# A change to a kernel

A Trainium2 kernel in raw Bass. Each change is traced through the code before it is run; then its result is given, and at the end why.

## The inputs

From the reference program:

~~~python
kernel_name = 'mk_recurrent_d2_jaxref_r8_6c4351'
~~~

The reference program's inputs, by name, type and shape:

~~~text
L0_attn_x: float32 [16, 512, 128]
L0_attn_x_proj_w: float32 [64, 128]
L0_attn_dt_proj_w: float32 [128, 32]
L0_attn_dt_proj_b: float32 [128]
L0_attn_A_log: float32 [128, 16]
L0_attn_D: float32 [128]
L0_attn_x_proj_b_w: float32 [64, 128]
L0_attn_dt_proj_b_w: float32 [128, 32]
L0_attn_dt_proj_b_b: float32 [128]
L0_attn_A_b_log: float32 [128, 16]
L0_attn_D_b: float32 [128]
L0_ffn_router_w: float32 [128, 8]
L0_ffn_w1: float32 [128, 512]
L0_ffn_b1: float32 [512]
L0_ffn_w2: float32 [512, 128]
L0_ffn_b2: float32 [128]
L1_attn_W_in: float32 [384, 128]
L1_attn_W_zxbcdt: float32 [772, 128]
L1_attn_conv_w: float32 [512, 4]
L1_attn_conv_b: float32 [512]
L1_attn_dt_bias: float32 [4]
L1_attn_A_log: float32 [4]
L1_attn_D_param: float32 [4]
L1_attn_norm_pre_w: float32 [128]
L1_attn_norm_gated_w: float32 [256]
L1_attn_W_out: float32 [128, 256]
L1_ffn_wqkv: float32 [2, 128, 1536]
L1_ffn_q_scale: float32 [2, 64]
L1_ffn_k_scale: float32 [2, 64]
L1_ffn_wo: float32 [2, 512, 128]
L1_ffn_ln_g: float32 [2, 128]
L1_ffn_ln_b: float32 [2, 128]
L1_ffn_w1: float32 [2, 128, 682]
L1_ffn_b1: float32 [2, 682]
L1_ffn_w2: float32 [2, 341, 128]
L1_ffn_b2: float32 [2, 128]
~~~

## The kernel

This version passes the check below. Parts that the changes do not touch are left out, as marked.

~~~python
from contextlib import ExitStack
import numpy as np
import concourse.bass as bass
from concourse import mybir
F32 = mybir.dt.float32
BF16 = mybir.dt.bfloat16
I32 = mybir.dt.int32
ALU = mybir.AluOpType
ACT = mybir.ActivationFunctionType
AX = mybir.AxisListType
NB, T, D = 16, 512, 128
P = 128
NT = T // P
NS, RK = 16, 32
FH = 512
NE = 8
HM, PM, DI = 4, 64, 256
TAPS = 4
HA, DH, INNER = 8, 64, 512
WIN = 64
HID = 341
HT = [(0, 128), (128, 128), (256, HID - 256)]
NL = 2
EPS = 1e-5
MASKED = -1e30
WIDTHS = [("wdelta", 2 * RK), ("wbc", 2 * 96), ("dtw", D), ("dtb", 2), ("Dfb", 2), ("b1", 4), ("b2", 1),
# ... lines 27 to 32 left out
CWIDTHS = [("ident", P), ("tri", P), ("lastrow", P), ("headsum", 2), ("selbase", 32),
           ("mcos", T), ("msin", T)]
TABLES = ("cosq", "sinq", "cosk", "sink")
def offsets(widths):
    at, out = 0, {}
    for name, n in widths:
        out[name] = (at, n)
        at += n
    return out, at
WOFF, WCOLS = offsets(WIDTHS)
COFF, CCOLS = offsets(CWIDTHS)
A_JOBS = ([("xT", "a_xT", 1), ("mean", "a_xn", 1), ("var", "a_ln", 1), ("dlow", "a_dlow", 1),
# ... lines 45 to 49 left out
B_JOBS = ([("ab0", "m_ld", 1)] + [(f"ab{q}", "m_ea", q) for q in range(1, NT)]
# ... lines 51 to 54 left out
NW = T // WIN
HALVES = [(slice(0, 64), 0), (slice(64, P), 1)]
UNITS = [(half, g) for half in range(2) for g in range(HA // 2)]
NU = len(UNITS)
UNIT = 4
LAG_T, LAG_V = 2, 3
UNITS_END = UNIT + NU + LAG_V
# ... lines 62 to 77 left out
CUT = 10
SCAN = 0
A_END = SCAN + 2 * NS - CUT
HEAD = A_END + 1
PRO = HEAD + 8
SCAN1 = PRO + 9
A_SLOTS = SCAN1 + CUT
LAYER = 11
LAYER_SLOTS = UNITS_END + 5
B_END = LAYER + NL * LAYER_SLOTS
B_SLOTS = B_END + 2
DONE = A_SLOTS + B_SLOTS
PACE = [(0, 1), (LAYER, 10), (LAYER + UNITS_END, A_END), (LAYER + LAYER_SLOTS, HEAD + 5), (LAYER + LAYER_SLOTS + 4, PRO),
        (LAYER + LAYER_SLOTS + UNITS_END, SCAN1), (B_SLOTS, A_SLOTS)]
def scan_slot(k):
    return SCAN1 + k if k < CUT else SCAN + k - CUT
OUT = 3
HOME = {f"{name}{k}": k % 2 if name == "B" else 2 for name in "BC" for k in range(2 * NS)}
HOME |= {f"v{l}{at}": OUT for l in range(NL) for at in range(2, NW, 2)}
HOME["G"] = OUT
def home(jobs):
    at, order = [], list(range(3))
    for name, _, _ in jobs:
        b = HOME.get(name, order[0])
        if b != OUT:
            order.remove(b)
            order.append(b)
        at.append(b)
    return at
def pace(slot):
    for (b0, a0), (b1, a1) in zip(PACE, PACE[1:]):
        if b0 <= slot <= b1:
            return a0 + (slot - b0) * (a1 - a0) // (b1 - b0)
PER = dict(load=16, store=16, a_mid=2, a_bch=2, a_bcr=2, a_zabs=2, a_zrel=2, a_top=4, a_h1=4, a_down=4,
           a_dA=2 * NS, a_Cs=2 * NS, a_bx=2 * NS, a_h=2 * NS, a_hc=2 * NS, a_yacc=2 * NS,
           m_xs=4, m_sz=2, m_ea=3, m_ld=4, m_L=4, m_M=4, m_Ce=3, m_xdt=2, m_sttmp=2, m_st=3, m_y2=2, m_y3=2,
           m_ysq=2, t_xs=2, f_xs=2 * NL, f_y=2 * NL, t_v=7 * NL, t_k=4 * NL, t_r=4 * NL, t_rln=4 * NL, t_clip=4 * NL, t_oT=4 * NL,
           f_gl=3 * NL, f_ha=3 * NL)
for _s in ("t_sq", "t_cos", "t_sin", "t_ss", "t_sum", "t_qk", "t_q", "t_max", "t_exp", "t_rinv", "t_P",
           "t_PT", "t_O"):
    PER[_s] = 8 * NL
for _s in ("f_xc", "f_sq", "f_ln", "f_r", "f_xr", "f_hn"):
    PER[_s] = NL
def build(nc, x, wpack, cpack, mask, tables, taps, rowpack, out):
    ctx = ExitStack()
    with ctx:
        def sb(name, shape, dt=F32):
            return ctx.enter_context(nc.sbuf_tensor(name, [P] + shape, dt))
        sems = {}
        def sem(name):
            if name not in sems:
                sems[name] = ctx.enter_context(nc.semaphore(name))
            return sems[name]
        def step(name, i, k=None):
            per = PER.get(name, 1)
            return sem(name), i * per + (per if k is None else k)
        def later(i):
            return not isinstance(i, int) or i > 0
        def before(name, i, k=None):
            per = PER.get(name, 1)
            return sem(name), i * per + ((per if k is None else k) - per)
        banks = [ctx.enter_context(nc.psum_tensor(f"bank{b}", [P, 512], F32)) for b in range(8)]
# ... lines 140 to 142 left out
        def place(ring, job):
            bs, jobs = rings[ring]
            n = [j[0] for j in jobs].index(job)
            b = homes[ring][n]
            return bs[b], b, homes[ring][:n].count(b), homes[ring].count(b)
        def bank(ring, job):
            return place(ring, job)[0]
        def reader(ring, job):
            _, jobs = rings[ring]
            n = [j[0] for j in jobs].index(job)
            same = [m for m in range(len(jobs)) if homes[ring][m] == homes[ring][n]]
            at = same.index(n)
            return jobs[same[at - 1]], at == 0
        def used(ring, job, i):
            return later(i) or not reader(ring, job)[1]
        def vacant(ring, job, i):
            (_, name, k), earlier = reader(ring, job)
            return before(name, i, k) if earlier else step(name, i, k)
        def full(ring, job):
            return sem(f"{ring}bank{place(ring, job)[1]}_full")
        def filled(ring, job, i):
            _, b, k, per = place(ring, job)
            return sem(f"{ring}bank{b}_full"), i * per + k + 1
        W = sb("W", [WCOLS])
        C = sb("C", [CCOLS])
        def w(name, a=0, b=None, rows=slice(0, P)):
            at, n = WOFF[name]
            return W[rows, at + a:at + (n if b is None else b)]
        def c(name, a=0, b=None, rows=slice(0, P)):
            at, n = COFF[name]
            return C[rows, at + a:at + (n if b is None else b)]
# ... lines 174 to 224 left out
        tmp2 = sb("tmp2", [2, T])
        ssq = sb("ssq", [NT, 2, HA])
        rqk = sb("rqk", [NT, 2, HA])
        mx = sb("mx", [2, 4])
        rsum = sb("rsum", [2, 4])
# ... lines 230 to 237 left out
        PT = sb("PT", [2, T])
# ... lines 239 to 257 left out
        def over(ap, n):
            return ap.unsqueeze(2).to_broadcast([ap.shape[0], ap.shape[1], n])
        def each(ap, n):
            return ap.unsqueeze(1).to_broadcast([ap.shape[0], n, ap.shape[1]])
        def wait_alone(e, name, i, k=None):
            per = PER.get(name, 1)
            value = i * per + (per if k is None else k)
            if not isinstance(i, int):
                value = e.snap(value)
            e.wait_ge(sem("setup"), SETUP)
            e.wait_ge(sem(name), value)
        x_v = x.rearrange("b (q p) d -> b p q d", p=P)
        out_v = out.rearrange("b (q p) d -> b p q d", p=P)
        def share(stage):
            at = [next(stage)]
            def upto(slot):
                while at[0] <= slot:
                    at[0] = next(stage, DONE)
            return upto
        def both(stage_a, stage_b):
            a, b = share(stage_a), share(stage_b)
            a(pace(0) - 1)
            for slot in range(B_SLOTS):
                b(slot)
                a(pace(slot + 1) - 1)
        def alone(stage):
            share(stage)(DONE - 1)
        def chain(*stages):
            for stage in stages:
                yield from stage
        def run(e, prologue, scan, head, stage_b, finish):
            def ready(i):
                return chain(prologue(i), scan(i, 0, CUT))
            def body(i):
                return chain(scan(i, CUT, 2 * NS), head(i))
# ... lines 293 to 311 left out
            def prologue(i):
                yield PRO
                if later(i):
                    sp.wait_ge(*before("a_xT", i))
                src = x_v[i] if isinstance(i, int) else x_v[bass.ds(i, 1)].rearrange("b p q d -> (b p) q d")
                sp.dma_start(x_tok[:, :, :], src).then_inc(sem("load"), 16)
            def scan(i, lo, hi):
                yield scan_slot(lo)
            def head(i):
                yield HEAD
            def stage_b(i, ended):
                yield 2
                if ended is not None:
                    finish(ended)
            def finish(i):
                sp.wait_ge(*step("xo", i))
                dst = out_v[i] if isinstance(i, int) else out_v[bass.ds(i, 1)].rearrange("b p q d -> (b p) q d")
                sp.dma_start(dst, xo[:, :].rearrange("p (q d) -> p q d", q=NT)).then_inc(sem("store"), 16)
# ... lines 330 to 382 left out
                def down(m):
                    pe.wait_ge(*step("a_h1", i, m + 1))
                    if m == 0:
                        if later(i):
                            pe.wait_ge(*before("a_y", i))
                    mm(y_acc[:, :], w("w2", m * D, m * D + D), h1[:, m % 2, :], start=(m == 0), stop=(m == 3))\
                        .then_inc(sem("a_down"), 1)
# ... lines 390 to 411 left out
                def accumulate(k):
                    pe.wait_ge(*step("a_hc", i, k + 1))
                    if k == 0:
                        pe.wait_ge(*step("a_fo", i))
                    for q in range(NT):
                        last = mm(y_acc[:, q * P:(q + 1) * P], hc[:, k % 2, q * P:(q + 1) * P], ident,
                                  start=(k == 0 and q == 0), stop=(k == 2 * NS - 1), is_transpose=True,
                                  skip_group_check=True)
                    last.then_inc(sem("a_yacc"), 1)
# ... lines 421 to 442 left out
            def norm_sum(ring, job, i, weights, rhs):
                if used(ring, job, i):
                    pe.wait_ge(*vacant(ring, job, i))
                b = bank(ring, job)
                mm(b[:, :], weights, rhs, start=True, stop=True).then_inc(full(ring, job), 1)
# ... lines 448 to 576 left out
                    def project(s):
                        for kind in ("q", "k"):
                            norm_sum("B", f"{kind}{l}{s}", i, xsh[:, s * P:(s + 1) * P], w(f"w{kind}{l}"))
                        for at in (2 * s + 1, 2 * s + 2):
                            if at < NW:
                                norm_sum("B", f"v{l}{at}", i, xsh[:, (at - 1) * WIN:(at + 1) * WIN], w(f"wv{l}"))
                    def channel_major(s):
                        for kind, name in enumerate(("qt", "kt")):
                            pe.wait_ge(*step("t_qk", i, 8 * l + 2 * s + kind + 1))
                            if used("B", f"{name}{l}{s}", i):
                                pe.wait_ge(*vacant("B", f"{name}{l}{s}", i))
                            b = bank("B", f"{name}{l}{s}")
                            for g in range(4):
                                last = nc.tensor.transpose(b[:, g * P:(g + 1) * P],
                                                           qtok[:, 2 * kind + s % 2, g * P:(g + 1) * P], ident)
                            last.then_inc(full("B", f"{name}{l}{s}"), 1)
# ... lines 593 to 608 left out
                    def turn(n):
                        pe.wait_ge(*step("t_P", i, NU * l + n + 1))
                        if used("B", f"PT{l}_{n}", i):
                            pe.wait_ge(*vacant("B", f"PT{l}_{n}", i))
                        b = bank("B", f"PT{l}_{n}")
                        for wi in range(4):
                            last = nc.tensor.transpose(b[:, wi * P:(wi + 1) * P], Pm[:, n % 3, wi * P:(wi + 1) * P], ident)
                        last.then_inc(full("B", f"PT{l}_{n}"), 1)
# ... lines 617 to 679 left out
            def finish(i):
                pe.wait_ge(*step("x2", i))
                for q in range(NT):
                    last = nc.tensor.transpose(o_acc[:, q * P:(q + 1) * P], x2[:, q * P:(q + 1) * P], ident)
                last.then_inc(sem("xo_full"), 1)
            run(pe, prologue, scan, head, stage_b, finish)
        @block.scalar
        def _(act):
# ... lines 688 to 690 left out
            def tables():
                nc.scalar.preload_act_table_set("natural_log_exp_and_others")
            def shifted(dst, src, name, after, i, k):
                act.wait_ge(*step(after, i, k))
                nc.scalar.copy(dst[0:64, 0:T], src[0:64, :]).then_inc(sem(name), 1)
                nc.scalar.copy(dst[64:P, 1:T + 1], src[64:P, :]).then_inc(sem(name), 1)
            tables()
            f(neg_a[:, :], w("alog"), ACT.Exp).then_inc(sem("expA"), 1)
            f(neg_am[:, :], alog_row, ACT.Exp).then_inc(sem("expA"), 1)
            act.wait_ge(sem("setup"), SETUP)
            def prologue(i):
# ... lines 702 to 715 left out
                b = bank("A", "var")
                f(xsq[:, :], b[:, :], ACT.Ln, bias=col_eps[:, 0:1]).then_inc(sem("a_ln"), 1)
                act.wait_ge(*step("a_ln", i))
                f(rstd[:, :], xsq[:, :], ACT.Exp, scale=-0.5).then_inc(sem("a_rstd"), 1)
                yield PRO + 3
                act.wait_ge(*filled("A", "dlow", i))
# ... lines 722 to 730 left out
                    b = bank("A", f"z{d}")
                    f(ez[:, d, :], b[:, :], ACT.Abs, bias=w("dtb", d, d + 1)).then_inc(sem("a_zabs"), 1)
                    f(zrel[:, d, :], b[:, :], ACT.Relu, bias=w("dtb", d, d + 1)).then_inc(sem("a_zrel"), 1)
                yield PRO + 5
                act.wait_ge(*step("a_zabs", i))
                f(ez[:, :, :], ez[:, :, :], ACT.Exp, scale=-1.0).then_inc(sem("a_ez"), 1)
                act.wait_ge(*step("a_ez", i))
                f(delta[:, :, :], ez[:, :, :], ACT.Ln, bias=col_one[:, 0:1]).then_inc(sem("a_lz"), 1)
                act.wait_ge(*step("a_rd", i))
                f(rt[:, 1], rt[:, 0], ACT.Exp).then_inc(sem("a_re"), 1)
                for m in range(4):
                    yield PRO + 5 + m // 2
                    act.wait_ge(*filled("A", f"up{m}", i))
                    b = bank("A", f"up{m}")
                    if m >= 2:
                        act.wait_ge(*step("a_down", i, m - 1))
                    f(h1[:, m % 2, :], b[:, :], ACT.Gelu_apprx_tanh, bias=w("b1", m, m + 1)).then_inc(sem("a_h1"), 1)
                tables()
                yield PRO + 7
                act.wait_ge(*filled("A", "rbc", i))
                b = bank("A", "rbc")
                nc.scalar.copy(rbc[:, :], b[:, :]).then_inc(sem("a_rbc"), 1)
                yield PRO + 8
                act.wait_ge(*step("a_fo", i))
                f(gate[:, :], fo[:, :], ACT.Silu).then_inc(sem("a_gate"), 1)
                tables()
            def scan(i, lo, hi):
                yield scan_slot(lo)
                if lo == 0:
                    act.wait_ge(*step("a_delta", i))
                for k in range(lo, hi):
                    yield scan_slot(k)
                    if k >= 2:
                        act.wait_ge(*step("a_h", i, k - 1))
                    f(dA[:, k % 2, :], delta[:, k // NS, :], ACT.Exp, scale=neg_a[:, k:k + 1])\
                        .then_inc(sem("a_dA"), 1)
                    act.wait_ge(*filled("A", f"C{k}", i))
                    b = bank("A", f"C{k}")
                    if k >= 2:
                        act.wait_ge(*step("a_hc", i, k - 1))
                    nc.scalar.copy(Cs[:, k % 2, :], b[:, :]).then_inc(sem("a_Cs"), 1)
                if hi == 2 * NS:
                    yield A_END
                    act.wait_ge(*step("a_yacc", i))
                    act.wait_ge(*step("a_gate", i))
                    nc.scalar.copy(ytok[:, :], y_acc[:, :]).then_inc(sem("a_ytok"), 1)
            def head(i):
                yield HEAD
                act.wait_ge(*filled("A", "hmean", i))
                b = bank("A", "hmean")
                f(xsq[:, :], b[:, :], ACT.Square).then_inc(sem("m_xsq"), 1)
                yield HEAD + 1
                act.wait_ge(*filled("A", "hvar", i))
                b = bank("A", "hvar")
                f(xsq[:, :], b[:, :], ACT.Ln, bias=col_eps[:, 0:1]).then_inc(sem("m_ln"), 1)
                act.wait_ge(*step("m_ln", i))
                f(xsq[:, :], xsq[:, :], ACT.Exp, scale=-0.5).then_inc(sem("m_r"), 1)
                yield HEAD + 2
                act.wait_ge(*step("m_q", i))
                f(xc[:, :], mq[:, :], ACT.Square).then_inc(sem("m_qsq"), 1)
                yield HEAD + 3
                act.wait_ge(*filled("A", "mss", i))
                b = bank("A", "mss")
                f(xsq[:, :], b[:, :], ACT.Ln, bias=col_eps[:, 0:1]).then_inc(sem("m_qln"), 1)
                act.wait_ge(*step("m_qln", i))
                f(xsq[:, :], xsq[:, :], ACT.Exp, scale=-0.5).then_inc(sem("m_qr"), 1)
                yield HEAD + 5
                act.wait_ge(*step("m_dtz", i))
                f(dtk[:, 1], dtk[:, 0], ACT.Abs).then_inc(sem("m_dabs"), 1)
                act.wait_ge(*step("m_dabs", i))
                f(dtk[:, 2], dtk[:, 1], ACT.Exp, scale=-1.0).then_inc(sem("m_dez"), 1)
                act.wait_ge(*step("m_dez", i))
                f(dtk[:, 3], dtk[:, 2], ACT.Ln, bias=col_one[:, 0:1]).then_inc(sem("m_dln"), 1)
                yield HEAD + 7
                act.wait_ge(*filled("A", "acl", i))
                b = bank("A", "acl")
                f(etot[:, :], b[:, 0:16], ACT.Exp).then_inc(sem("m_etot"), 1)
                act.wait_ge(*step("m_dlast", i))
                f(decay[:, :], dlast[:, :], ACT.Exp).then_inc(sem("m_decay"), 1)
            def stage_b(i, ended):
                for q in range(NT):
                    yield q // 2
                    act.wait_ge(*step("m_ld", i, q + 1))
                    f(big2[:, q], big2[:, q], ACT.Exp).then_inc(sem("m_L"), 1)
                    if q > 0:
                        act.wait_ge(*filled("B", f"ab{q}", i))
                        b = bank("B", f"ab{q}")
                        f(big1[:, q], b[:, :].rearrange("p (h l) -> p h l", h=HM), ACT.Exp).then_inc(sem("m_ea"), 1)
                yield 2
                if ended is not None:
                    finish(ended)
                act.wait_ge(*step("a_x1", i))
                nc.scalar.copy(x1b[:, :], x1[:, :]).then_inc(sem("m_x1b"), 1)
                for t in range(4):
                    yield 5
                    act.wait_ge(*filled("B", f"cx{t}", i))
                    b = bank("B", f"cx{t}")
                    f(xbc[:, t, :], b[:, :], ACT.Silu, bias=w("convb", t, t + 1)).then_inc(sem("m_xs"), 1)
                for t in range(2):
                    act.wait_ge(*filled("B", f"mz{t}", i))
                    b = bank("B", f"mz{t}")
                    f(sz[:, t, :], b[:, :], ACT.Silu).then_inc(sem("m_sz"), 1)
                tables()
                yield 6
                shifted(xs0, xn2, "t_xs", "m_xn", i, 1)
                act.wait_ge(*filled("B", "bt", i))
                b = bank("B", "bt")
                nc.scalar.copy(btok[:, :, :], b[:, :].rearrange("p (q n) -> p q n", q=NT)).then_inc(sem("m_bt"), 1)
                yield 9
                for g in range(2):
                    act.wait_ge(*step("m_y3", i, g + 1))
                    f(tmp2[:, g, :], y3[:, g, :], ACT.Square).then_inc(sem("m_ysq"), 1)
                yield 10
                act.wait_ge(*filled("B", "yss", i))
                b = bank("B", "yss")
                f(rsB[:, :], b[:, :], ACT.Ln, bias=col_eps[:, 0:1]).then_inc(sem("m_yln"), 1)
                act.wait_ge(*step("m_yln", i))
                f(rsB[:, :], rsB[:, :], ACT.Exp, scale=-0.5).then_inc(sem("m_yr"), 1)
                for l in range(NL):
                    at_l = LAYER + l * LAYER_SLOTS
                    for s in range(UNITS_END):
                        yield at_l + s
                        n = s - UNIT
                        if s < NT:
                            for kind, name in enumerate(("q", "k")):
                                act.wait_ge(*filled("B", f"{name}{l}{s}", i))
                                b = bank("B", f"{name}{l}{s}")
                                if s > 0:
                                    act.wait_ge(*step("t_ss", i, 8 * l + 2 * s - 1 + kind))
                                f(sq[:, kind, :], b[:, :], ACT.Square).then_inc(sem("t_sq"), 1)
                            for at in (2 * s + 1, 2 * s + 2):
                                if at < NW:
                                    act.wait_ge(*filled("B", f"v{l}{at}", i))
                                    b = bank("B", f"v{l}{at}")
                                    nc.scalar.copy(vt[:, at - 1, :], b[:, :]).then_inc(sem("t_v"), 1)
                            act.wait_ge(*step("t_clip", i, 4 * l + s + 1))
                            f(rqk[:, s], ssq[:, s], ACT.Ln).then_inc(sem("t_rln"), 1)
                            act.wait_ge(*step("t_rln", i, 4 * l + s + 1))
                            f(rqk[:, s], rqk[:, s], ACT.Exp, scale=-0.5).then_inc(sem("t_r"), 1)
                        if 2 <= s < 2 + NT:
                            at = s - 2
                            act.wait_ge(*filled("B", f"qt{l}{at}", i))
                            b = bank("B", f"qt{l}{at}")
                            for hh in range(2):
                                r = slice(hh * DH, (hh + 1) * DH)
                                nc.scalar.copy(qbd[r, :, 2 * at:2 * at + 2, hh * WIN:(hh + 1) * WIN],
                                               b[r, :].rearrange("p (g w t) -> p g w t", g=4, w=2)).then_inc(sem("t_q"), 1)
                            act.wait_ge(*filled("B", f"kt{l}{at}", i))
                            b = bank("B", f"kt{l}{at}")
                            nc.scalar.copy(kT[:, :, at * P:(at + 1) * P], b[:, :].rearrange("p (g t) -> p g t", g=4))\
                                .then_inc(sem("t_k"), 1)
                        if LAG_T <= n < NU + LAG_T:
                            k = n - LAG_T
                            act.wait_ge(*filled("B", f"PT{l}_{k}", i))
                            b = bank("B", f"PT{l}_{k}")
                            if k >= 2:
                                act.wait_ge(*step("t_O", i, NU * l + k - 1))
                            nc.scalar.copy(PT[:, k % 2, :], b[:, :]).then_inc(sem("t_PT"), 1)
                        if 0 <= n < NU:
                            act.wait_ge(*step("t_max", i, NU * l + n + 1))
                            if n >= 2:
                                act.wait_ge(*step("t_rinv", i, NU * l + n - 1))
                            if n >= 3:
                                act.wait_ge(*filled("B", f"PT{l}_{n - 3}", i))
                            b = bank("B", f"S{l}_{n}")
                            for wi in range(4):
                                last = f(Pm[:, n % 3, wi * P:(wi + 1) * P], b[:, wi * P:(wi + 1) * P], ACT.Exp,
                                         bias=mx[:, n % 2, wi:wi + 1], accum_out=rsum[:, n % 2, wi:wi + 1])
                            last.then_inc(sem("t_exp"), 1)
                        if LAG_V <= n < NU + LAG_V and (n - LAG_V) % 2 == 1:
                            k = n - LAG_V
                            half, g = UNITS[k]
                            act.wait_ge(*step("t_O", i, NU * l + k + 1))
                            nc.scalar.copy(oT[:, g - 1:g + 1, half * 256:(half + 1) * 256],
                                           o_acc[:, :].rearrange("p (g t) -> p g t", g=2)).then_inc(sem("t_oT"), 1)
                    yield at_l + UNITS_END
                    yield at_l + UNITS_END + 1
                    act.wait_ge(*filled("B", f"lmean{l}", i))
                    b = bank("B", f"lmean{l}")
                    f(tmp2[:, 0, :], b[:, :], ACT.Square).then_inc(sem("f_sq"), 1)
                    yield at_l + UNITS_END + 2
                    act.wait_ge(*filled("B", f"lvar{l}", i))
                    b = bank("B", f"lvar{l}")
                    f(rsB[:, :], b[:, :], ACT.Ln, bias=col_eps[:, 0:1]).then_inc(sem("f_ln"), 1)
                    act.wait_ge(*step("f_ln", i, l + 1))
                    f(rsB[:, :], rsB[:, :], ACT.Exp, scale=-0.5).then_inc(sem("f_r"), 1)
                    yield at_l + UNITS_END + 3
                    for m, (at, n) in enumerate(HT):
                        act.wait_ge(*filled("B", f"fg{l}{m}", i))
                        b = bank("B", f"fg{l}{m}")
                        if m >= 2:
                            act.wait_ge(*step("f_ha", i, 3 * l + m - 1))
                        f(gl[0:n, m % 2, :], b[0:n, :], ACT.Gelu, bias=w(f"fb1_{l}", 3 + m, 4 + m, rows=slice(0, n)))\
                            .then_inc(sem("f_gl"), 1)
                    tables()
                yield B_END
                act.wait_ge(*step("f_y", i))
                f(tmp2[:, 0, :], yB[:, :], ACT.Silu).then_inc(sem("g2"), 1)
                tables()
            def finish(i):
                act.wait_ge(*step("xo_full", i))
                if later(i):
                    act.wait_ge(*before("store", i))
                nc.scalar.copy(xo[:, :], o_acc[:, :]).then_inc(sem("xo"), 1)
            run(act, prologue, scan, head, stage_b, finish)
        @block.vector
        def _(dve):
            v = nc.vector
            steps = [0]
            def done(ins):
                steps[0] += 1
                ins.then_inc(sem("setup"), 1)
                dve.wait_ge(sem("setup"), steps[0])
            done(v.memset(inv128[:, :], 1.0 / D))
            done(v.memset(inv256[:, :], 1.0 / DI))
            done(v.memset(col_eps[:, :], EPS))
            done(v.memset(col_one[:, :], 1.0))
            done(v.memset(hpad[:, :], 0.0))
            done(v.memset(xs0[:, :], 0.0))
            done(v.memset(qbd[:, :, :, :], 0.0))
            dve.wait_ge(sem("consts"), 16)
            dve.wait_ge(sem("weights"), 16)
            dve.wait_ge(sem("taps"), 16)
            dve.wait_ge(sem("tables"), 16 * NL)
            dve.wait_ge(sem("scales"), 16)
            dve.wait_ge(sem("expA"), 2)
            done(v.tensor_copy(ident16[:, :], ident))
            done(v.tensor_tensor(centre[:, :], ident, inv128[:, :], ALU.subtract))
            dve.wait_ge(sem("mask"), 16)
            done(v.tensor_copy(mask16[:, :], Pm[:, :, :].rearrange("p a b -> p (a b)")[:, 0:640]))
            done(v.tensor_copy(sel16[0:96, :], c("selbase", rows=slice(0, 96))))
            done(v.tensor_scalar(neg_a[:, :], neg_a[:, :], -1.0, None, ALU.mult))
            done(v.tensor_scalar(neg_am[:, :], neg_am[:, :], -1.0, None, ALU.mult))
            done(v.tensor_tensor(dsum[:, :], w("Dfb", 0, 1), w("Dfb", 1, 2), ALU.add))
            done(v.tensor_scalar(w("mwz"), w("mwz"), w("npre"), None, ALU.mult))
            done(v.tensor_scalar(w("mwc"), w("mwc"), w("npre"), None, ALU.mult))
            for k in range(TAPS):
                done(v.tensor_tensor(wc_f[:, k, :], w("mwc"), wc_f[:, k, :], ALU.mult))
            done(v.tensor_scalar(w("mwdt"), w("mwdt"), w("npre"), None, ALU.mult))
            for g in range(2):
                done(v.tensor_scalar(wout_f[:, g, :], wout_f[:, g, :], w("ngate", g, g + 1), None, ALU.mult))
            for l in range(NL):
                for n in range(len(TABLES)):
                    at = (l * len(TABLES) + n) * DH
                    done(v.tensor_tensor(rot[:, l, n], rot[:, l, n], each(tmp1[:, 0, at:at + DH], NT), ALU.mult))
            assert steps[0] == SETUP
            def prologue(i):
                yield PRO + 1
                yield PRO + 2
                dve.wait_ge(*step("a_rstd", i))
                b = bank("A", "mean")
                v.tensor_tensor(xn[:, :], b[:, :], rstd[:, :], ALU.mult).then_inc(sem("a_xn"), 1)
                yield PRO + 3
                for d in range(2):
                    dve.wait_ge(*filled("A", f"bc{d}", i))
                    b = bank("A", f"bc{d}")
                    dve.wait_ge(*step("a_bch", i, d + 1))
                    v.tensor_tensor(bcr[0:96, d, :], b[0:96, :], parts[0:96, d, :], ALU.subtract)\
                        .then_inc(sem("a_bcr"), 1)
                dve.wait_ge(*step("a_bcr", i))
                for r in (slice(32, 64), slice(64, 96)):
                    v.tensor_copy(parts[r, :, :], bcr[r, :, :]).then_inc(sem("a_mid"), 1)
                yield PRO + 4
                dve.wait_ge(*filled("A", "router", i))
                b = bank("A", "router")
                lg = b[:, 0:NT * NE].rearrange("p (q e) -> p q e", q=NT)
                v.tensor_reduce(rs[:, 0, :], lg, AX.X, ALU.max).then_inc(sem("a_rmax"), 1)
                dve.wait_ge(*step("a_rmax", i))
                v.tensor_tensor(rt[:, 0], lg, over(rs[:, 0, :], NE), ALU.subtract).then_inc(sem("a_rd"), 1)
# ... lines 1000 to 1054 left out
                    o, a, b = hst[:, k % 2, :], dA[:, k % 2, :], b[:, :]
                    if d:
                        o, a, b = o[:, ::-1], a[:, ::-1], b[:, ::-1]
                    v.tensor_tensor_scan(o, a, b, 0.0, ALU.mult, ALU.add).then_inc(sem("a_h"), 1)
                if hi == 2 * NS:
                    yield A_END
                    dve.wait_ge(*step("a_yback", i))
                    v.scalar_tensor_tensor(out=ys[:, :], in0=xn[:, :], scalar=dsum[:, 0:1], in1=y_acc[:, :],
                                           op0=ALU.mult, op1=ALU.add).then_inc(sem("a_y"), 1)
                    dve.wait_ge(*step("a_y", i))
                    dve.wait_ge(*step("a_gate", i))
                    v.tensor_tensor(ys[:, :], ys[:, :], gate[:, :], ALU.mult).then_inc(sem("a_yg"), 1)
                    dve.wait_ge(*step("a_yg", i))
                    if later(i):
                        dve.wait_ge(*before("m_x1b", i))
                    v.tensor_tensor(x1[:, :], xT[:, :], ys[:, :], ALU.add).then_inc(sem("a_x1"), 1)
            def head(i):
                yield HEAD + 1
                b = bank("A", "hmean")
                dve.wait_ge(*step("m_r", i))
                v.tensor_tensor(xn2[:, :], b[:, :], xsq[:, :], ALU.mult).then_inc(sem("m_xn"), 1)
                yield HEAD + 2
                dve.wait_ge(*filled("A", "mq", i))
                b = bank("A", "mq")
                v.tensor_tensor(xc[:, :], b[:, :], c("mcos"), ALU.mult).then_inc(sem("m_t1"), 1)
                dve.wait_ge(*filled("A", "mqr", i))
                b = bank("A", "mqr")
                v.tensor_tensor(xsq[:, :], b[:, :], c("msin"), ALU.mult).then_inc(sem("m_t2"), 1)
                yield HEAD + 3
                dve.wait_ge(*step("m_qr", i))
                v.tensor_tensor(hpad[:, 3:3 + T], mq[:, :], xsq[:, :], ALU.mult).then_inc(sem("m_h"), 1)
                yield HEAD + 4
                dve.wait_ge(*filled("A", "mdt", i))
                b = bank("A", "mdt")
                v.tensor_tensor(dtk[:, 0], b[:, 0:16], dtb_row, ALU.add).then_inc(sem("m_dtz"), 1)
                dve.wait_ge(*step("m_dtz", i))
                v.tensor_scalar(dtk[:, 4], dtk[:, 0], 0.0, None, ALU.max).then_inc(sem("m_drel"), 1)
                yield HEAD + 5
                dve.wait_ge(*step("m_dez", i))
                v.tensor_scalar(dtk[:, 5], dtk[:, 2], 1.0 / 3, -0.5, ALU.mult, ALU.add).then_inc(sem("m_dp1"), 1)
                v.tensor_scalar(dtm[:, :], dtk[:, 2], 1.0 / 128, None, ALU.is_lt).then_inc(sem("m_dm"), 1)
                dve.wait_ge(*step("m_dp1", i))
                v.tensor_tensor(dtk[:, 6], dtk[:, 5], dtk[:, 2], ALU.mult).then_inc(sem("m_dp2"), 1)
                dve.wait_ge(*step("m_dp2", i))
                v.scalar_tensor_tensor(out=dtk[:, 7], in0=dtk[:, 6], scalar=1.0, in1=dtk[:, 2],
                                       op0=ALU.add, op1=ALU.mult).then_inc(sem("m_dp3"), 1)
                wait_alone(dve, "m_dp3", i)
                dve.wait_ge(*step("m_dm", i))
                dve.wait_ge(*step("m_dln", i))
                v.copy_predicated(dtk[:, 3], dtm[:, :], dtk[:, 7]).then_inc(sem("m_dsel"), 1)
                dve.wait_ge(*step("m_dsel", i))
                dve.wait_ge(*step("m_drel", i))
                v.tensor_tensor(dt[:, :], dtk[:, 3], dtk[:, 4], ALU.add).then_inc(sem("m_dt"), 1)
                dve.wait_ge(*step("m_dt", i))
                v.tensor_tensor(dta[:, :], dt[:, :], neg_am[:, :], ALU.mult).then_inc(sem("m_dta"), 1)
                yield HEAD + 6
                dve.wait_ge(*filled("A", "acs", i))
                b = bank("A", "acs")
                v.tensor_copy(acs[:, :], b[:, 0:16]).then_inc(sem("m_acs"), 1)
                yield HEAD + 7
                dve.wait_ge(*filled("A", "acl", i))
                b = bank("A", "acl")
                dve.wait_ge(*step("m_etot", i))
                dve.wait_ge(*step("m_acs", i))
                v.tensor_tensor(dlast[:, :], b[:, 0:16], acs[:, :], ALU.subtract).then_inc(sem("m_dlast"), 1)
            def stage_b(i, ended):
                for q in range(NT):
                    yield q // 2
                    dve.wait_ge(*filled("B", f"ab{q}", i))
                    b = bank("B", f"ab{q}")
                    for h in range(HM):
                        n = q * HM + h
                        last = v.tensor_scalar(big2[:, q, h, :], b[:, h * P:(h + 1) * P], acs[:, n:n + 1], 0.0,
                                               ALU.subtract, ALU.min)
                    last.then_inc(sem("m_ld"), 1)
                yield 6
                dve.wait_ge(*filled("B", "G", i))
                b = bank("B", "G")
                G = b[:, :].rearrange("p (q l) -> p q l", q=NT)
                v.tensor_tensor(G, G, each(c("tri"), NT), ALU.mult).then_inc(sem("m_G"), 1)
                yield 7
                dve.wait_ge(*step("m_G", i))
                for q in range(NT):
                    dve.wait_ge(*step("m_L", i, q + 1))
                    v.tensor_tensor(big2[:, q], big2[:, q], each(G[:, q, :], HM), ALU.mult).then_inc(sem("m_M"), 1)
                for g in range(2):
                    dve.wait_ge(*filled("B", f"xt{g}", i))
                    b = bank("B", f"xt{g}")
                    dts = dt[:, :].rearrange("p (q h) -> p q h", q=NT)[:, :, 2 * g:2 * g + 2]
                    v.tensor_tensor(xdt[:, :, 2 * g:2 * g + 2, :],
                                    b[:, :].rearrange("p (q h d) -> p q h d", q=NT, h=2),
                                    dts.unsqueeze(3).to_broadcast([P, NT, 2, PM]), ALU.mult)\
                        .then_inc(sem("m_xdt"), 1)
                yield 8
                for q in range(NT - 1):
                    dve.wait_ge(*filled("B", f"st{q}", i))
                    b = bank("B", f"st{q}")
                    add = b[:, 0:256].rearrange("p (h d) -> p h d", h=HM)
                    if q == 0:
                        v.tensor_copy(st[:, 0], add).then_inc(sem("m_st"), 1)
                    else:
                        dve.wait_ge(*step("m_st", i, q))
                        v.tensor_tensor(sttmp[:, :, :], st[:, q - 1], over(etot[:, q * HM:(q + 1) * HM], PM), ALU.mult)\
                            .then_inc(sem("m_sttmp"), 1)
                        dve.wait_ge(*step("m_sttmp", i, q))
                        v.tensor_tensor(st[:, q], sttmp[:, :, :], add, ALU.add).then_inc(sem("m_st"), 1)
                yield 9
                for g in range(2):
                    dve.wait_ge(*filled("B", f"y{g}", i))
                    b = bank("B", f"y{g}")
                    v.scalar_tensor_tensor(out=tmp1[:, g, :], in0=xbc[:, g, :], scalar=w("mD", g, g + 1), in1=b[:, :],
                                           op0=ALU.mult, op1=ALU.add).then_inc(sem("m_y2"), 1)
                yield 10
                dve.wait_ge(*filled("B", "mo", i))
                b = bank("B", "mo")
                dve.wait_ge(*step("m_yr", i))
                v.tensor_tensor(tmp1[:, 0, :], b[:, :], rsB[:, :], ALU.mult).then_inc(sem("m_sm1"), 1)
                for l in range(NL):
                    at_l = LAYER + l * LAYER_SLOTS
                    yield at_l
                    if l == 0:
                        dve.wait_ge(*step("m_sm", i))
                    for s in range(UNITS_END):
                        yield at_l + s
                        n = s - UNIT
                        if s < NT:
                            for kind, name in enumerate(("q", "k")):
                                k = 8 * l + 2 * s + kind
                                dve.wait_ge(*filled("B", f"{name}{l}{s}", i))
                                b = bank("B", f"{name}{l}{s}")
                                dve.wait_ge(*step("t_sq", i, k + 1))
                                if s > 0:
                                    dve.wait_ge(*step("t_sum", i, k - 1))
                                heads = b[:, :].rearrange("p (h d) -> p h d", h=HA)
                                v.tensor_tensor(tmp1[:, kind, :].rearrange("p (h d) -> p h d", h=HA), heads,
                                                each(rot[:, l, 2 * kind, s, :], HA), ALU.mult).then_inc(sem("t_cos"), 1)
                                for z in range(2):
                                    o = slice(z * 32, z * 32 + 32)
                                    other = slice(32 - z * 32, 64 - z * 32)
                                    last = v.tensor_tensor(
                                        tmp2[:, kind, :].rearrange("p (h d) -> p h d", h=HA)[:, :, o], heads[:, :, other],
                                        each(rot[:, l, 2 * kind + 1, s, o], HA), ALU.mult)
                                last.then_inc(sem("t_sin"), 1)
                                v.tensor_reduce(ssq[:, s, kind, :], sq[:, kind, :].rearrange("p (h d) -> p h d", h=HA),
                                                AX.X, ALU.add).then_inc(sem("t_ss"), 1)
                            dve.wait_ge(*step("t_ss", i, 8 * l + 2 * s + 2))
                            v.tensor_scalar(ssq[:, s], ssq[:, s], 1e-24, None, ALU.max).then_inc(sem("t_clip"), 1)
                        if 1 <= n < NU + 1:
                            k = n - 1
                            dve.wait_ge(*step("t_exp", i, NU * l + k + 1))
                            if k >= 2:
                                dve.wait_ge(*step("t_P", i, NU * l + k - 1))
                            v.reciprocal(rinv[:, k % 2, :], rsum[:, k % 2, :]).then_inc(sem("t_rinv"), 1)
                        if 0 <= n < NU:
                            dve.wait_ge(*filled("B", f"S{l}_{n}", i))
                            b = bank("B", f"S{l}_{n}")
                            windows = b[:, :].rearrange("p (w j) -> p w j", w=4)
                            if n >= 2:
                                dve.wait_ge(*step("t_exp", i, NU * l + n - 1))
                            v.tensor_reduce(mx[:, n % 2, :], windows, AX.X, ALU.max, negate=True).then_inc(sem("t_max"), 1)
                    yield at_l + UNITS_END
                    dve.wait_ge(*filled("B", f"wo{l}", i))
                    b = bank("B", f"wo{l}")
                    for r, o in HALVES:
                        v.tensor_tensor(xs0[r, o:o + T], xs0[r, o:o + T], b[r, :], ALU.add).then_inc(sem("f_xs"), 1)
                    yield at_l + UNITS_END + 1
                    yield at_l + UNITS_END + 2
                    dve.wait_ge(*step("f_r", i, l + 1))
                    b = bank("B", f"lmean{l}")
                    v.tensor_tensor(tmp2[:, 1, :], b[:, :], rsB[:, :], ALU.mult).then_inc(sem("f_xr"), 1)
                    dve.wait_ge(*step("f_xr", i, l + 1))
                    v.tensor_scalar(tmp1[:, 1, :], tmp2[:, 1, :], w(f"lg{l}"), w(f"lb{l}"), ALU.mult, ALU.add)\
                        .then_inc(sem("f_hn"), 1)
                    yield at_l + UNITS_END + 3
                    for m, (at, n) in enumerate(HT):
                        dve.wait_ge(*filled("B", f"fa{l}{m}", i))
                        b = bank("B", f"fa{l}{m}")
                        dve.wait_ge(*step("f_gl", i, 3 * l + m + 1))
                        v.scalar_tensor_tensor(out=ha[0:n, m, :], in0=b[0:n, :],
                                               scalar=w(f"fb1_{l}", m, m + 1, rows=slice(0, n)), in1=gl[0:n, m % 2, :],
                                               op0=ALU.add, op1=ALU.mult).then_inc(sem("f_ha"), 1)
                    yield at_l + UNITS_END + 4
                    dve.wait_ge(*filled("B", f"fd{l}", i))
                    b = bank("B", f"fd{l}")
                    for r, o in HALVES:
                        dst = xs0[r, o:o + T] if l + 1 < NL else yB[r, :]
                        v.scalar_tensor_tensor(out=dst, in0=b[r, :], scalar=w(f"fb2_{l}", rows=r), in1=xs0[r, o:o + T],
                                               op0=ALU.add, op1=ALU.add).then_inc(sem("f_y"), 1)
                yield B_END
                dve.wait_ge(*step("g2", i))
                v.tensor_tensor(tmp1[:, 0, :], sm[:, :], tmp2[:, 0, :], ALU.mult).then_inc(sem("x2a"), 1)
                dve.wait_ge(*step("x2a", i))
                v.tensor_tensor(x2[:, :], x1b[:, :], tmp1[:, 0, :], ALU.add).then_inc(sem("x2"), 1)
            def finish(i):
                pass
            run(dve, prologue, scan, head, stage_b, finish)
        @block.gpsimd
        def _(pool):
            g_ = nc.gpsimd
            pool.wait_ge(sem("setup"), SETUP)
            prior = []
            def prologue(i):
                yield PRO + 4
                pool.wait_ge(*step("a_mid", i))
                if prior:
                    pool.wait_ge(*prior[-1])
                g_.tensor_tensor(parts[64:96, :, :], bcr[64:96, :, :], parts[64:96, :, :], ALU.subtract)\
                    .then_inc(sem("a_parts"), 1)
                pool.wait_ge(*step("a_parts", i))
            def scan(i, lo, hi):
                if lo:
                    prior.clear()
                for k in range(lo, hi):
                    yield scan_slot(k)
                    pool.wait_ge(*step("a_h", i, k + 1))
                    pool.wait_ge(*step("a_Cs", i, k + 1))
                    if k >= 2:
                        pool.wait_ge(*step("a_yacc", i, k - 1))
                    if prior:
                        pool.wait_ge(*prior[-1])
                    g_.tensor_tensor(hc[:, k % 2, :], hst[:, k % 2, :], Cs[:, k % 2, :], ALU.mult)\
                        .then_inc(sem("a_hc"), 1)
                    prior.append(step("a_hc", i, k + 1))
            def head(i):
                yield HEAD + 2
                pool.wait_ge(*step("m_t1", i))
                pool.wait_ge(*step("m_t2", i))
                if prior:
                    pool.wait_ge(*prior[-1])
                g_.tensor_tensor(mq[:, :], xc[:, :], xsq[:, :], ALU.add).then_inc(sem("m_q"), 1)
                prior.append(step("m_q", i))
            def stage_b(i, ended):
                yield 6
                pool.wait_ge(*step("m_xs", i, 4))
                for q in range(1, NT):
                    pool.wait_ge(*step("m_ea", i, q))
                    if prior:
                        pool.wait_ge(*prior[-1])
                    g_.tensor_tensor(big1[:, q], big1[:, q], each(xbc[:, 3, q * P:(q + 1) * P], HM), ALU.mult)\
                        .then_inc(sem("m_Ce"), 1)
                    prior.append(step("m_Ce", i, q))
                yield 7
                pool.wait_ge(*step("m_xdt", i))
                pool.wait_ge(*step("m_decay", i))
                if prior:
                    pool.wait_ge(*prior[-1])
                g_.tensor_tensor(xdd[:, :, :, :].rearrange("p q h d -> p (q h) d"),
                                 xdt[:, :, :, :].rearrange("p q h d -> p (q h) d"), over(decay[:, :], PM), ALU.mult)\
                    .then_inc(sem("m_xdd"), 1)
                prior.append(step("m_xdd", i))
                yield 9
                for g in range(2):
                    pool.wait_ge(*step("m_y2", i, g + 1))
                    pool.wait_ge(*step("m_sz", i, g + 1))
                    if prior:
                        pool.wait_ge(*prior[-1])
                    g_.tensor_tensor(y3[:, g, :], tmp1[:, g, :], sz[:, g, :], ALU.mult).then_inc(sem("m_y3"), 1)
                    prior.append(step("m_y3", i, g + 1))
                yield 10
                pool.wait_ge(*step("m_sm1", i))
                if prior:
                    pool.wait_ge(*prior[-1])
                g_.tensor_tensor(sm[:, :], tmp1[:, 0, :], mq[:, :], ALU.add).then_inc(sem("m_sm"), 1)
                prior.append(step("m_sm", i))
                for l in range(NL):
                    for s in range(UNITS_END):
                        yield LAYER + l * LAYER_SLOTS + s
                        n = s - UNIT
                        if s < NT:
                            for kind, name in enumerate(("qt", "kt")):
# ... lines 1325 to 1333 left out
                                prior.append(step("t_sum", i, k + 1))
                            pool.wait_ge(*step("t_r", i, 4 * l + s + 1))
                            for kind in range(2):
                                k = 8 * l + 2 * s + kind
                                pool.wait_ge(*prior[-1])
                                tok = qtok[:, 2 * kind + s % 2, :].rearrange("p (h d) -> p h d", h=HA)
                                g_.tensor_tensor(tok, tok, over(rqk[:, s, kind, :], DH), ALU.mult).then_inc(sem("t_qk"), 1)
                                prior.append(step("t_qk", i, k + 1))
                        if 1 <= n < NU + 1:
# ... lines 1343 to 1348 left out
            def finish(i):
                pass
            run(pool, prologue, scan, head, stage_b, finish)
SETUP = 7 + 4 + 3 + 2 + TAPS + 1 + 2 + len(TABLES) * NL
def shape_constants():
    cp = np.zeros((P, CCOLS), np.float32)
    def put(name, a):
        at, n = COFF[name]
        cp[:a.shape[0], at:at + n] = a
# ... lines 1358 to 1373 left out
    put("mcos", np.tile(np.concatenate([np.cos(fr), np.cos(fr)], 0), (16, 1)))
    put("msin", np.tile(np.concatenate([-np.sin(fr), np.sin(fr)], 0), (16, 1)))
# ... lines 1376 to 1388 left out
def lay_out(g):
    wp = np.zeros((P, WCOLS), np.float32)
    def put(name, a):
        at, n = WOFF[name]
        wp[:a.shape[0], at:at + n] = a.reshape(a.shape[0], -1)
# ... lines 1394 to 1440 left out
    rows = np.concatenate([np.tile(g["L1_attn_dt_bias"], NT), np.tile(g["L1_attn_A_log"], NT)] + scales)
    return wp, np.ascontiguousarray(g["L1_attn_conv_w"].T), rows
def kernel(**inputs):
# ... lines 1444 to 1451 left out
    args = [nc.dram_tensor(k, a.shape, F32, kind="ExternalInput").ap() for k, a in arrays.items()]
    out = nc.dram_tensor("out", (NB, T, D), F32, kind="ExternalOutput").ap()
# ... lines 1454 to 1456 left out
~~~

## The check

Each version is built for the chip and then run in the instruction-level simulator with its race detector on. The run must end, and the outputs must be finite and agree with the reference within bounds. A version can fail by a data race, a semaphore race, a deadlock, NaN or inf, wrong values, a read of memory that it has not written, or a refusal by the build. The simulator fills memory that was never written with NaN and refuses most reads of bytes that still belong to an earlier tile. The race detector takes semaphore waits and drains, with what follows from them, as order. Queue order serves between TensorE's matmuls and transposes, except in the row-tile case below; on another engine it does not order a compute instruction's write after an earlier compute instruction's read, whatever the distance. It also counts as data races, when nothing orders them, two engines on one PSUM bank and 32-partition quadrant, reads included; two matmuls from different row tiles of one tiling mode into one bank and quadrant; and two Pool instructions in which different Q7 cores both read or both write the same 16 partitions, the cores being counted from each operand's start partition. A wait on an engine's compute instruction covers its earlier compute instructions. Most reads of SBUF or PSUM bytes last written under another tensor's name are refused, padding included.

## Change 1, to the kernel above

~~~diff
--- before.py
+++ after.py
@@ -858,15 +858,17 @@
                                 if s > 0:
                                     act.wait_ge(*step("t_ss", i, 8 * l + 2 * s - 1 + kind))
                                 f(sq[:, kind, :], b[:, :], ACT.Square).then_inc(sem("t_sq"), 1)
+                        if 1 <= s <= NT:
+                            act.wait_ge(*step("t_clip", i, 4 * l + s))
+                            f(rqk[:, s - 1], ssq[:, s - 1], ACT.Ln).then_inc(sem("t_rln"), 1)
+                            act.wait_ge(*step("t_rln", i, 4 * l + s))
+                            f(rqk[:, s - 1], rqk[:, s - 1], ACT.Exp, scale=-0.5).then_inc(sem("t_r"), 1)
+                        if s < NT:
                             for at in (2 * s + 1, 2 * s + 2):
                                 if at < NW:
                                     act.wait_ge(*filled("B", f"v{l}{at}", i))
                                     b = bank("B", f"v{l}{at}")
                                     nc.scalar.copy(vt[:, at - 1, :], b[:, :]).then_inc(sem("t_v"), 1)
-                            act.wait_ge(*step("t_clip", i, 4 * l + s + 1))
-                            f(rqk[:, s], ssq[:, s], ACT.Ln).then_inc(sem("t_rln"), 1)
-                            act.wait_ge(*step("t_rln", i, 4 * l + s + 1))
-                            f(rqk[:, s], rqk[:, s], ACT.Exp, scale=-0.5).then_inc(sem("t_r"), 1)
                         if 2 <= s < 2 + NT:
                             at = s - 2
                             act.wait_ge(*filled("B", f"qt{l}{at}", i))
@@ -1182,12 +1184,12 @@
                                 k = 8 * l + 2 * s + kind
                                 dve.wait_ge(*filled("B", f"{name}{l}{s}", i))
                                 b = bank("B", f"{name}{l}{s}")
-                                dve.wait_ge(*step("t_sq", i, k + 1))
                                 if s > 0:
                                     dve.wait_ge(*step("t_sum", i, k - 1))
                                 heads = b[:, :].rearrange("p (h d) -> p h d", h=HA)
                                 v.tensor_tensor(tmp1[:, kind, :].rearrange("p (h d) -> p h d", h=HA), heads,
                                                 each(rot[:, l, 2 * kind, s, :], HA), ALU.mult).then_inc(sem("t_cos"), 1)
+                                dve.wait_ge(*step("t_sq", i, k + 1))
                                 for z in range(2):
                                     o = slice(z * 32, z * 32 + 32)
                                     other = slice(32 - z * 32, 64 - z * 32)
~~~

### Trace

1. The hunks.
- ACT, hunk 1: the Ln/Exp pair on `rqk`/`ssq` moves from after the `vt` copies of slot s to slot s+1. It now sits after that slot's two Squares and before the `vt` copies. It touches `t_clip`, `t_rln` and `t_r`, with index s-1 and guard `1 <= s <= NT`.
- DVE, hunk 2: `dve.wait_ge(*step("t_sq", i, k + 1))` moves from before the `t_cos` product to after it. It touches the ring B bank of `q{l}{s}` / `k{l}{s}`, `tmp1`, `tmp2` and `sq`.

2. Counts in hunk 1.
- PER is 4*NL = 8 for `t_clip`, `t_rln` and `t_r`.
- For l=0, s=1, the wait is `t_clip` 1 and it works on `ssq[:, 0]`. For s=3 it is count 3 and column 2. For s=4 it is count 4 and column 3.
- For l=1, s=1, the wait is count 5. At s=4 it is 8.
- UNITS_END = 4+8+3 = 15, so s=4 exists. Four pairs run per layer, and each count matches its column.
- The Exp still follows `step("t_rln", i, 4 * l + s)`, so its read of the Ln output is ordered.

3. Does Pool get stuck on the later `t_r`?
- Pool at slot s makes both `t_sum` increments before `pool.wait_ge(*step("t_r", i, 4 * l + s + 1))`.
- At l=0, s=0 it waits for `t_r` 1, which ACT gives in slot 1 after Squares 3 and 4.
- Square 3 needs `q01` full and `t_ss` 1. Square 4 needs `k01` full and `t_ss` 2.
- DVE makes both `t_ss` increments in its slot 0 with no need of `t_r`. DVE's slot 1 needs `t_sum` 1 and 2, which Pool has already made before it blocks.
- No cycle appears among ACT, DVE and Pool.
- PE's `channel_major(s)` needs `t_qk`, hence `t_r`, hence project(s+1). The PE slot order and the B_JOBS list are partly left out in `stage_b` and above it. ACT consumes `qt{l}{s-2}` two slots late, which leaves room, but the printed lines do not settle the PE order.

4. Data of the moved pair.
- `ssq[:, s - 1]` is written by the reduce and clipped in place. `t_clip` covers both.
- DVE at slot s writes `ssq[:, s]`, a different column.
- Pool reads `rqk[:, s, kind, :]` after `t_r` s+1, which the Exp of that column increments. These bytes are ordered.

5. Hunk 2, the bank read. Take l=0, s=0, kind=0, k=0.
- ACT: `act.wait_ge(*filled("B", f"{name}{l}{s}", i))`, then `f(sq[:, kind, :], b[:, :], ACT.Square)`, which increments `t_sq` to 1. It reads the whole bank on all four quadrants.
- DVE: `dve.wait_ge(*filled("B", f"{name}{l}{s}", i))` on the same value of the same semaphore. With s=0 there is no `t_sum` wait. Then `v.tensor_tensor(tmp1[:, kind, :]..., heads, ...)` reads `heads`, a view of the same `b[:, :]`.
- Does anything put the Square before this product? The `t_sq` 1 wait now stands after it. Earlier DVE waits (`m_sm` on Pool, `m_yr` on ACT) cover only ACT instructions issued before this Square.
- Does anything put the product before the Square? ACT at s=0 waits on nothing but the fill. `t_cos` is not among ACT's waits.
- The two reads of one bank and all its quadrants are therefore unordered, and both are released by the same matmul increment.

6. A middle and a last trip.
- At s=2, kind=1, l=0, k=5: DVE waits `t_sum` 4, and Pool's fourth sum follows product 4. ACT waits `t_ss` 4. Neither wait covers the other engine's access of k=5.
- At l=1, s=3, kind=1, k=15: the waits are `t_sum` 14 and `t_ss` 14, with the same gap.
- The Trainium skill's page on PSUM says that two engines on one bank and quadrant collide, a ScalarE read with a VectorE read included, and that the chip does not arbitrate. The check counts the same pairing.

7. Remaining uses of the moved wait.
- The `t_sin` products read the bank after the `t_sq` wait, so they stay ordered after the Square. The reduce reads `sq` after it as well.
- `tmp1[:, kind]` at s=0, l=0 was last read by Pool for `m_y3` and `m_sm`, and `m_sm` is waited for. For s>0, `t_sum` k-1 frees it.
- `tmp2` is written only after the wait. Operands are legal: one PSUM input and SBUF outputs.

8. Weighing.
- The `t_cos` product against the Square on the bank of `q00` is unordered on every schedule and arises at the first attention slot. It recurs on all sixteen tiles of an iteration.
- The hidden PE order leaves only a weak possibility of a hang.
- The expected first failure is a PSUM bank conflict reported as a data race.

Verdict before the run: it fails with a data race (chance of passing: 3 in 100).

### Result

The version failed with a data race.

~~~text
PsumBankConflict: PSUM bank conflict (core 0): DVE READ(bank6) and the earlier Activation READ(bank6) both use PSUM bank 6, partitions 0-31, and nothing orders them: the earlier instruction is Activation instruction #180 and engine DVE is only synchronized with Activation instructions through #178.
Prior Instruction I-6101 : ACT Activation wait:S[Bbank2_full]>=7 out=[dt.float32@Pm_set:[[1536, 128], [1, 512]]] in=[dt.float32@bank6_set:[[512, 128], [1, 512]], 0, 1, 0] func=ActivationFunctionType.Square  update:S[t_sq]++1
Current Instruction I-9716 : DVE TensorTensor wait:S[Bbank2_full]>=7 out=[dt.float32@tmp1_set:[[1024, 128], [1, 512]]] in=[dt.float32@bank6_set:[[512, 128], [1, 512]], dt.float32@rot_set:[[2048, 128], [0, 8], [1, 64]]] op=AluOpType.mult  update:S[t_cos]++1
~~~

## Trying a fix

Step 5 found it: Activation #180, the Square on bank6, and the DVE product that increments `t_cos` both wait only for `Bbank2_full` 7. DVE is synchronized through #178. The `t_sq` wait must precede that first read; ACT's moved Ln/Exp pair can stay.

~~~diff
--- before.py
+++ after.py
@@ -1187,8 +1187,8 @@
                                 if s > 0:
                                     dve.wait_ge(*step("t_sum", i, k - 1))
+                                dve.wait_ge(*step("t_sq", i, k + 1))
                                 heads = b[:, :].rearrange("p (h d) -> p h d", h=HA)
                                 v.tensor_tensor(tmp1[:, kind, :].rearrange("p (h d) -> p h d", h=HA), heads,
                                                 each(rot[:, l, 2 * kind, s, :], HA), ALU.mult).then_inc(sem("t_cos"), 1)
-                                dve.wait_ge(*step("t_sq", i, k + 1))
                                 for z in range(2):
                                     o = slice(z * 32, z * 32 + 32)
~~~

The `t_cos` product, both `t_sin` products and the reduce again follow Square k+1, for both kinds and all slots. The wait count is unchanged, and Square needs only the fill and an earlier `t_ss`, so no cycle arises there. The remaining risk is the deferred `t_r`: if the left-out PE order puts `channel_major(s)` before `project(s + 1)`, the kernel deadlocks. ACT's use of `qt` two slots later makes that order less likely, but not impossible. Chance of passing: 83 in 100.

The patched version passed the check.

The run confirms that the restored wait removes the conflict and that, in the simulator, the deferred `t_r` does not deadlock; it was not run on a chip. The patch cures the fault. It gives up hunk 2, the product issued before the Square's wait, and keeps hunk 1. An ACT wait on `t_cos` k+1 before the Square would also order the pair, untested.

## Why change 1 failed

The rule comes from the check and the Trainium skill's PSUM page: two engines may not use one PSUM bank and 32-partition quadrant unordered, reads included. Before the change, `dve.wait_ge(*step("t_sq", i, k + 1))` stood ahead of DVE's first read of the bank and kept the readers apart.

A run on a chip would go wrong if the reads overlapped: such reads raise `PSUM_COLLISION` and mostly return wrong data. This version was not run on a chip.

The trace in hindsight. The forecast was right. Step 5 decided it, and step 6 recounts correctly. Step 3 left the PE order of `project` and `channel_major` open, because lines are left out. The patched version keeps the moved Ln/Exp pair, so its pass settles in the simulator that the later `t_r` neither hangs nor races; on a chip this is not run.

To carry over. When a wait is moved past an access of a PSUM bank, check whether it was also the only order against another engine's read or write of the same bank and quadrant: a shared fill wait orders both readers after the matmul but not against each other.
